# A change to a kernel

A Trainium2 kernel in raw Bass. Each change is traced through the code before it is run; then its result is given, and at the end why.

## The inputs

From the reference program:

~~~python
kernel_name = 'mk_perceiver_d2_seqx_r4_f9bd15'
~~~

The reference program's inputs, by name, type and shape:

~~~text
x: float32 [16, 64, 256]
ctx_1024: float32 [16, 256, 256]
L0_xattn_Wv: float32 [256, 256]
L0_xattn_Wk: float32 [256, 256]
L0_xattn_Wq: float32 [256, 256]
L0_xattn_Wo: float32 [256, 256]
L0_xattn_bo: float32 [256]
L0_attn_Wq: float32 [256, 256]
L0_attn_Wk: float32 [256, 256]
L0_attn_Wv: float32 [256, 256]
L0_attn_Wgamma: float32 [256, 16]
L0_attn_Wf1: float32 [256, 16]
L0_attn_Wf2: float32 [16, 256]
L0_attn_Wog1: float32 [256, 16]
L0_attn_Wog2: float32 [16, 256]
L0_attn_norm_w: float32 [256]
L0_attn_Wo: float32 [256, 256]
L0_ffn_wq: float32 [256, 256]
L0_ffn_bq: float32 [256]
L0_ffn_wk: float32 [256, 256]
L0_ffn_bk: float32 [256]
L0_ffn_wv: float32 [256, 256]
L0_ffn_bv: float32 [256]
L0_ffn_wo: float32 [256, 256]
L0_ffn_bo: float32 [256]
L0_ffn_ln1_g: float32 [256]
L0_ffn_ln1_b: float32 [256]
L0_ffn_ln2_g: float32 [256]
L0_ffn_ln2_b: float32 [256]
L0_ffn_wr: float32 [256, 8]
L0_ffn_w1: float32 [8, 256, 1024]
L0_ffn_b1: float32 [8, 1024]
L0_ffn_w2: float32 [8, 1024, 256]
L0_ffn_b2: float32 [8, 256]
L1_xattn_w_proj: float32 [256, 256]
L1_xattn_b_proj: float32 [256]
L1_attn_W_DQ: float32 [256, 64]
L1_attn_W_UQ: float32 [64, 256]
L1_attn_W_QR: float32 [64, 128]
L1_attn_W_DKV: float32 [256, 64]
L1_attn_W_UK: float32 [64, 256]
L1_attn_W_UV: float32 [64, 256]
L1_attn_W_KR: float32 [256, 8]
L1_attn_W_O: float32 [256, 256]
L1_ffn_W_base: float32 [256, 256]
L1_ffn_b_base: float32 [256]
L1_ffn_W_enc: float32 [8, 256, 64]
L1_ffn_b_enc: float32 [8, 64]
L1_ffn_W_dec: float32 [8, 64, 256]
L1_ffn_b_dec: float32 [8, 256]
L1_ffn_W_down: float32 [8, 256, 64]
L1_ffn_b_down: float32 [8, 64]
L1_ffn_W_up: float32 [8, 64, 256]
L1_ffn_b_up: float32 [8, 256]
L1_ffn_connected_idx: int32 [8]
~~~

## The kernel

This version passes the check below. Parts that the changes do not touch are left out, as marked.

~~~python
from contextlib import ExitStack
import concourse.bass as bass
from concourse import mybir
ALU = mybir.AluOpType
ACT = mybir.ActivationFunctionType
F32 = mybir.dt.float32
BF16 = mybir.dt.bfloat16
I32 = mybir.dt.int32
U32 = mybir.dt.uint32
AX = mybir.AxisListType
P = 128
B = 16
T = 64
S = 256
D = 256
H = 16
HD = D // H
KD = D // P
TOK = B * T
NT = TOK // P
HH = H // KD
VA = HD + 1
EPS = 1e-5
ONE = 1
FP32_EPS = 2.0 ** -23
DROPOUT = 0.2
class Scope:
# ... lines 28 to 30 left out
    def __init__(self, nc, stage):
        self.nc, self.stage, self.stack, self.sems = nc, stage, ExitStack(), []
# ... lines 33 to 35 left out
    def __exit__(self, *why):
        Scope.ended += self.sems
        return self.stack.__exit__(*why)
    def sb(self, name, shape, dtype=F32):
        return self.stack.enter_context(self.nc.sbuf_tensor(f"{self.stage}_{name}", shape, dtype))
    def ps(self, name, shape, dtype=F32):
        return self.stack.enter_context(self.nc.psum_tensor(f"{self.stage}_{name}", shape, dtype))
    def sem(self, name):
        self.sems.append(Scope.pool.pop(0))
        return self.sems[-1]
    def gather_sem(self, name):
        return Scope.whole.enter_context(self.nc.semaphore(f"{self.stage}_{name}"))
    def block(self):
        ended, Scope.ended = Scope.ended, []
        nums = sorted(sem.num for sem in ended)
# ... lines 51 to 56 left out
        for sem in ended:
            self.nc.sync.sem_inc(sem, ONE)
        Scope.pool += ended
        return self.nc.Block()
POOL = 96
def start_semaphores(nc, stack):
    Scope.pool, Scope.ended = [stack.enter_context(nc.semaphore(f"pooled{i}")) for i in range(POOL)], []
    Scope.whole = stack
    for sem in Scope.pool:
        nc.gpsimd.sem_inc(sem, ONE)
class Steps:
    def __init__(self, eng, sem, start=0):
        self.eng, self.sem, self.start, self.n = eng, sem, start, 0
    def link(self, ins):
        ins.then_inc(self.sem, 1)
# ... lines 72 to 78 stand in the diff
        self.std = sc.sb(f"{name}_std", [P, NT])
        self.rstd = sc.sb(f"{name}_rstd", [P, NT])
        self.ring = NT if keep is not None else 4
# ... lines 82 to 88 stand in the diff
    def variances(self, dve, g):
        for t in (2 * g, 2 * g + 1):
            dve.wait_ge(self.moments_ready, ONE + t + 1)
            self.nc.vector.bn_aggr(self.meanvar[:, t, :], self.parts[:, t, :]).then_inc(self.var_ready, 1)
    def roots(self, act, g):
        act.wait_ge(self.var_ready, ONE + 2 * g + 2)
        self.nc.scalar.activation(self.std[:, 2 * g:2 * g + 2], self.meanvar[:, 2 * g:2 * g + 2, 1], ACT.Sqrt, bias=self.eps[:, 0:1]).then_inc(self.std_ready, 1)
    def inverses(self, dve, g):
        dve.wait_ge(self.std_ready, ONE + g + 1)
        self.nc.vector.reciprocal(self.rstd[:, 2 * g:2 * g + 2], self.std[:, 2 * g:2 * g + 2]).then_inc(self.rstd_ready, 1)
    def scale(self, dve, t):
        dve.wait_ge(self.rstd_ready, ONE + t // 2 + 1)
        if t >= self.ring:
            dve.wait_ge(self.turned, ONE + t - self.ring + 1)
        self.nc.vector.tensor_scalar(self.rows[:, t % self.ring, :], self.src[:, t, :], self.meanvar[:, t, 0:1], self.rstd[:, t:t + 1], ALU.subtract, ALU.mult).then_inc(self.scaled, 1)
    def turn(self, pe, t):
        pe.wait_ge(self.scaled, ONE + t + 1)
        if t >= 2:
            pe.wait_ge(self.taken, ONE + t - 1)
        for k in range(KD):
            mm = self.nc.tensor.transpose(self.turned_ps[t % 2][:, k, :], self.rows[:, t % self.ring, k * P:(k + 1) * P], self.ident[:, :])
        mm.then_inc(self.turned, 1)
    def take(self, act, t):
        act.wait_ge(self.turned, ONE + t + 1)
        cols = slice(t * P, (t + 1) * P)
        if self.gain is None:
            ins = self.nc.scalar.activation(self.xnT[:, :, cols], self.turned_ps[t % 2][:, 0:KD, :], ACT.Copy)
# ... lines 116 to 118 left out
        ins.then_inc(self.taken, 1)
def norm_project_stage(nc, stage, src, eps, ident, xnT, jobs=(), N=512, gain=None, shift=None, keep=None):
    per, chunks, RING = N // P, TOK // N, 4
    with Scope(nc, stage) as sc:
        normed = Normed(nc, sc, "x", src, eps, ident, xnT, gain, shift, keep)
        acc = [sc.ps(f"acc{j}", [P, 512]) for j in range(RING)]
        acc_mm, acc_read = sc.sem("acc_mm"), sc.sem("acc_read")
        with sc.block() as block:
# ... lines 127 to 140 left out
            def _(pe):
                for t in range(per):
                    normed.turn(pe, t)
                for c in range(chunks):
                    for j in range(max(len(jobs), per)):
                        if j < len(jobs):
                            n = c * len(jobs) + j
                            parts, outs = jobs[j]
                            if j == 0:
                                pe.wait_ge(normed.taken, ONE + per * (c + 1))
# ... lines 151 to 174 left out
def recurrence_projections_stage(nc, stage, X, eps, ident, xnT, W, rows, r, low_f, low_g, gate):
    N = 512
    RING = 4
    same_head = rows["same_head"]
    with Scope(nc, stage) as sc:
        normed = Normed(nc, sc, "x", X, eps, ident, xnT)
        acc = [sc.ps(f"acc{j}", [P, N]) for j in range(RING)]
        n_ps = [sc.ps(f"n_ps{j}", [P, N]) for j in range(KD)]
        (acc_mm, acc_read, k_done, sq_ready, n_mm, n_taken, len_ready, n_ready, unit_ready, a_ready, faded_ready, twice_ready, q_ready) = (sc.sem(n) for n in (
            "acc_mm", "acc_read", "k_done", "sq_ready", "n_mm", "n_taken", "len_ready", "n_ready", "unit_ready", "a_ready", "faded_ready", "twice_ready", "q_ready"))
        def cols(c):
            return slice(c * N, (c + 1) * N)
        def read(c, name):
            return ONE + c * len(RJOBS) + RJOBS.index(name) + 1
        with sc.block() as block:
            @block.vector
            def _(dve):
                def squares(c, m):
                    dve.wait_ge(acc_read, read(c, f"k{m}"))
                    nc.vector.tensor_tensor(r["k"][:, m, cols(c)], r["k"][:, m, cols(c)], r["k_sig"][:, m, cols(c)], ALU.mult).then_inc(k_done, 1)
                    dve.wait_ge(k_done, ONE + KD * c + m + 1)
                    nc.vector.tensor_tensor(r["a"][:, m, cols(c)], r["k"][:, m, cols(c)], r["k"][:, m, cols(c)], ALU.mult).then_inc(sq_ready, 1)
                def lengths(c, m):
                    dve.wait_ge(n_taken, ONE + KD * c + m + 1)
                    nc.vector.tensor_scalar(r["k_sig"][:, m, cols(c)], r["k_sig"][:, m, cols(c)], 1e-12, None, ALU.max).then_inc(len_ready, 1)
                def inverse_lengths(c, m):
                    dve.wait_ge(len_ready, ONE + KD * c + m + 1)
                    nc.vector.reciprocal(r["k_sig"][:, m, cols(c)], r["k_sig"][:, m, cols(c)]).then_inc(n_ready, 1)
                def units(c, m):
                    dve.wait_ge(n_ready, ONE + KD * c + m + 1)
                    nc.vector.tensor_tensor(r["k"][:, m, cols(c)], r["k"][:, m, cols(c)], r["k_sig"][:, m, cols(c)], ALU.mult).then_inc(unit_ready, 1)
                def decays(c, m):
                    dve.wait_ge(unit_ready, ONE + KD * c + m + 1)
                    dve.wait_ge(twice_ready, ONE + KD * c + m + 1)
                    nc.vector.scalar_tensor_tensor(r["a"][:, m, cols(c)], r["k"][:, m, cols(c)], -1.0, r["gamma"][:, m, cols(c)], ALU.mult, ALU.mult).then_inc(a_ready, 1)
# ... lines 210 to 310 left out
def gated_output_stage(nc, stage, history, ident, gate, gated, gain, Wo, X, eps):
    with Scope(nc, stage) as sc:
        normed = Normed(nc, sc, "g", gated, eps, ident, sc.sb("outT", [P, KD, TOK]), gain)
# ... lines 314 to 317 left out
        with sc.block() as block:
# ... lines 319 to 342 left out
            def _(dve):
                def gating(n):
                    m, bh, h4 = units[n]
                    dve.wait_ge(h_mm, ONE + n + 1)
                    cols = slice(m * P + h4 * 4 * HD, m * P + (h4 + 1) * 4 * HD)
                    tiles = slice(bh * 4, bh * 4 + 4)
                    for j in range(2):
                        rows = slice(j * T, (j + 1) * T)
# ... lines 351 to 377 left out
            def _(act):
                for g in range(2):
                    normed.roots(act, g)
                for t in range(NT):
                    if t in (2, 4):
                        normed.roots(act, t // 2 + 1)
                    normed.take(act, t)
def attention_inputs_stage(nc, stage, X, Y, eps, ident, xnT, gain, shift, wq, bq, wk, bk, wv, bv, ones, par, QT, keys, vblk):
    N = 512
    with Scope(nc, stage) as sc:
        first = Normed(nc, sc, "x", X, eps, keep=Y)
        second = Normed(nc, sc, "y", Y, eps, ident, xnT, gain, shift)
# ... lines 390 to 394 left out
            def _(pool):
                nc.gpsimd.memset(vblk[:, :, :, :], 0.0).then_inc(zeroed, 1)
# ... lines 397 to 483 left out
def project_stage(nc, stage, jobs):
    N = 512
    with Scope(nc, stage) as sc:
        RING = 4
        acc = [sc.ps(f"acc{j}", [P, N]) for j in range(RING)]
        acc_mm, acc_read = sc.sem("acc_mm"), sc.sem("acc_read")
        work = [(job, slice(c * N, (c + 1) * N)) for job in jobs for c in range(TOK // N)]
        with sc.block() as block:
            @block.tensor
            def _(pe):
                for n, ((parts, outs), cols) in enumerate(work):
                    if n >= RING:
                        pe.wait_ge(acc_read, ONE + n - RING + 1)
                    for i, (w, src) in enumerate(parts):
                        mm = nc.tensor.matmul(acc[n % RING][0:outs[0][0].shape[0], :], w, src[:, cols], start=(i == 0), stop=(i == len(parts) - 1))
                    mm.then_inc(acc_mm, 1)
            @block.scalar
            def _(act):
                for n, ((parts, outs), cols) in enumerate(work):
                    act.wait_ge(acc_mm, ONE + n + 1)
                    for out, func, bias in outs:
                        ins = nc.scalar.activation(out[:, cols], acc[n % RING][0:out.shape[0], :], func, **({} if bias is None else {"bias": bias}))
                    ins.then_inc(acc_read, 1)
def half_jobs(weights, xnT, outs_of):
    return [([(weights[:, k, m * P:(m + 1) * P], xnT[:, k, :]) for k in range(KD)], outs_of(m)) for m in range(weights.shape[2] // P)]
def recurrence_stage(nc, stage, r, same_head, head_of, diag, history, spare):
    U = 8
# ... lines 511 to 519 left out
        o_ps = sc.ps("o_ps", [P, 8, HH, U])
        par_ps = [sc.ps(f"par_ps{i}", [P, 2 * KD, B, U]) for i in range(2)]
        update = sc.ps("update", [P, KD, B, HD])
        cleared, par_ready, v_ready, o_mm, o_taken = (sc.sem(n) for n in ("cleared", "par_ready", "v_ready", "o_mm", "o_taken"))
# ... lines 524 to 639 left out
            def _(sp):
                for name, tile in tiles.items():
                    src = d[name]
                    if len(tile.shape) == 3 and len(src.shape) == 2:
                        src = src.rearrange("(k p) n -> p k n", p=P)
                    sp.dma_start(tile[tuple(slice(None) for _ in tile.shape)], src).then_inc(loaded, 16)
                sp.wait_ge(loaded, ONE + 16 * len(tiles))
# ... lines 647 to 651 left out
            def _(pool):
                nc.gpsimd.memset(tile, value).then_inc(filled, 1)
# ... lines 654 to 669 left out
        o_ps = sc.ps("o_ps", [P, 2, 2 * KD, T])
# ... lines 671 to 887 left out
def batch_attention_stage(nc, stage, X, QT, KT, vblk, ident, WoT, bo, ones, limit=None, scale=1.0):
# ... lines 889 to 891 left out
    with Scope(nc, stage) as sc:
# ... lines 893 to 901 left out
        o_ps = sc.ps("o_ps", [P, 2, KD, P])
# ... lines 903 to 913 left out
        with sc.block() as block:
            @block.tensor
            def _(pe):
                def scores(u):
                    if u >= 1:
                        pe.wait_ge(shifted_ready, ONE + 4 * u)
                    for i in range(2):
                        for g in range(G):
                            for j in range(2):
                                b = 4 * u + 2 * i + j
                                for r in range(4):
                                    rows = slice(32 * r, 32 * r + 32)
# ... lines 926 to 973 left out
            def _(pool):
                for u in range(NU):
                    for r in range(4):
                        pool.wait_ge(rden_ready, ONE + 4 * u + r + 1)
                        nc.gpsimd.tensor_tensor(of_bank(u, r), of_bank(u, r), rden[u % 2][:, r, :].unsqueeze(2).to_broadcast([P, 8, T]), ALU.mult).then_inc(p_ready, 1)
# ... lines 979 to 1008 left out
            def _(dve):
# ... lines 1010 to 1012 left out
                def shift(u, r):
# ... lines 1014 to 1051 left out
E = 8
# ... lines 1053 to 1056 left out
def routing_stage(nc, stage, hT, wr, upto, all_ones, expert_ids, slot, slot_kept, weight):
    with Scope(nc, stage) as sc:
# ... lines 1059 to 1061 left out
        chosen = sc.sb("chosen", [P, NT, 2])
# ... lines 1063 to 1071 left out
        row = sc.sb("row", [P, NT, 2])
# ... lines 1073 to 1075 left out
        logits_mm, onehot_ready, count_mm, shift_ready, exp_ready, dve_step = (sc.sem(n) for n in ("logits_mm", "onehot_ready", "count_mm", "shift_ready", "exp_ready", "dve_step"))
# ... lines 1077 to 1091 left out
            def _(act):
                act.wait_ge(shift_ready, ONE + 1)
                nc.scalar.activation(expd[:, :, :], shifted[:, :, :], ACT.Exp).then_inc(exp_ready, 1)
                nc.scalar.activation(top2[:, :, :], top2[:, :, :], ACT.Exp).then_inc(exp_ready, 1)
# ... lines 1096 to 1138 left out
            def _(sp):
                for e in range(E):
                    sp.dma_start(buf_d[e * CAP:(e + 1) * CAP, :].rearrange("(c p) d -> p c d", p=P), zeros[:, :].rearrange("p (c d) -> p c d", c=CAP // P)).then_inc(cleared, 16)
            @block.gpsimd
            def _(pool):
                pool.wait_ge(cleared, ONE + 16 * E)
                for t in range(NT):
                    for c in range(2):
                        nc.gpsimd.indirect_dma_start(out=buf_d, out_offset=bass.IndirectOffsetOnAxis(ap=slot_kept[:, t, c:c + 1], axis=0), in_=xn[:, t, :], in_offset=None,
                                                     bounds_check=ROWS - 1, oob_is_err=False).then_inc(scattered, 16)
                pool.wait_ge(scattered, 16 * 2 * NT)
def experts_stage(nc, stage, w1_d, w2_d, buf_d, y_d, w1, w2, w_in, b1, b2, ones, gain, shift, ident):
    with Scope(nc, stage) as sc:
        rows = [sc.sb(f"rows{j}", [P, 2, D]) for j in range(2)]
# ... lines 1153 to 1162 left out
        with sc.block() as block:
# ... lines 1164 to 1227 left out
            def _(dve):
                with dve.Fori(0, E // 2) as two:
                    for j in range(2):
# ... lines 1231 to 1238 left out
                        nc.vector.tensor_scalar(y[j][:, :, :], y_ps[j][:, :, :], 1.0 - DROPOUT, None, ALU.mult).then_inc(y_ready, 1)
def combine_stage(nc, stage, X, Y, y_d, slot, weight):
    RING = 4
    with Scope(nc, stage) as sc:
        got = [sc.sb(f"got{i}", [P, D]) for i in range(RING)]
        got_in = [sc.gather_sem(f"got_in{i}") for i in range(RING)]
        used, dve_step = sc.sem("used"), sc.sem("dve_step")
        with sc.block() as block:
            @block.gpsimd
            def _(pool):
                for n in range(2 * NT):
                    if n >= RING:
                        pool.wait_ge(used, ONE + n - RING + 1)
                    nc.gpsimd.indirect_dma_start(out=got[n % RING][:, :], out_offset=None, in_=y_d,
                                                 in_offset=bass.IndirectOffsetOnAxis(ap=slot[:, n // 2, n % 2:n % 2 + 1], axis=0)).then_inc(got_in[n % RING], 16)
            @block.vector
            def _(dve):
                step = Steps(dve, dve_step)
                step.link(nc.vector.tensor_tensor(X[:, :, :], X[:, :, :], Y[:, :, :], ALU.add))
                for n in range(2 * NT):
                    dve.wait_ge(got_in[n % RING], 16 * (n // RING + 1))
                    dve.wait_ge(used, ONE + n)
                    nc.vector.scalar_tensor_tensor(X[:, n // 2, :], got[n % RING][:, :], weight[:, n // 2, n % 2:n % 2 + 1], X[:, n // 2, :], ALU.mult, ALU.add).then_inc(used, 1)
def value_blocks_stage(nc, stage, srcT, weights, vblk):
    with Scope(nc, stage) as sc:
        y_ps = [sc.ps(f"y_ps{i}", [P, 2, D]) for i in range(NT // 2)]
        y_mm, y_act, y_dve = sc.sem("y_mm"), sc.sem("y_act"), sc.sem("y_dve")
        def take(copy, i, e, done):
            for b in range(2):
                copy(vblk[e * T:(e + 1) * T, 4 * i + b:4 * i + 4:2, :, e * HD:(e + 1) * HD],
                     y_ps[i][b * T:(b + 1) * T, :, :].rearrange("p t (h e d) -> p t h e d", h=HH, e=2)[:, :, :, e, :]).then_inc(done, 1)
        with sc.block() as block:
            @block.tensor
            def _(pe):
                for t in range(NT):
                    nc.tensor.matmul(y_ps[t // 2][:, t % 2, :], srcT[:, t * P:(t + 1) * P], weights[:, :], start=True, stop=True).then_inc(y_mm, 1)
            @block.scalar
            def _(act):
                for i in range(NT // 2):
                    act.wait_ge(y_mm, ONE + 2 * i + 2)
                    take(lambda out, y: nc.scalar.activation(out, y, ACT.Copy), i, 0, y_act)
            @block.vector
            def _(dve):
                for i in range(NT // 2):
                    dve.wait_ge(y_act, ONE + 2 * i + 2)
                    take(nc.vector.tensor_copy, i, 1, y_dve)
G4 = 4
def rotate_stage(nc, stage, Q, Q_swap, K, KR, KR_swap, cos, sin):
    def over_positions(table):
        return table[:, :].unsqueeze(1).to_broadcast([P, B, T])
    def batches(ap):
        return ap.rearrange("p (b t) -> p b t", b=B)
    with Scope(nc, stage) as sc:
        dve_step, pool_step, kr_ready = sc.sem("dve_step"), sc.sem("pool_step"), sc.sem("kr_ready")
        with sc.block() as block:
            @block.vector
            def _(dve):
                step = Steps(dve, dve_step)
                step.link(nc.vector.tensor_tensor(batches(KR[:, :]), batches(KR[:, :]), over_positions(cos), ALU.mult))
                dve.wait_ge(pool_step, ONE + 1)
                step.link(nc.vector.tensor_tensor(KR[:, :], KR[:, :], KR_swap[:, :], ALU.add))
                for g in range(G4):
                    nc.vector.tensor_tensor(K[:, g, :], K[:, g, :], KR[:, :], ALU.add).then_inc(kr_ready, 1)
                    step.link(nc.vector.tensor_tensor(batches(Q[:, g, :]), batches(Q[:, g, :]), over_positions(cos), ALU.mult))
                    dve.wait_ge(pool_step, ONE + g + 2)
                    step.link(nc.vector.tensor_tensor(Q[:, g, :], Q[:, g, :], Q_swap[:, g, :], ALU.add))
            @block.gpsimd
            def _(pool):
                nc.gpsimd.tensor_tensor(batches(KR_swap[:, :]), batches(KR_swap[:, :]), over_positions(sin), ALU.mult).then_inc(pool_step, 1)
                for g in range(G4):
                    nc.gpsimd.tensor_tensor(batches(Q_swap[:, g, :]), batches(Q_swap[:, g, :]), over_positions(sin), ALU.mult).then_inc(pool_step, 1)
# ... lines 1310 to 1439 stand in the diff
        ident = sc.sb("ident", [P, P])
        par4, par16 = (sc.sb(n, [P, 2]) for n in ("par4", "par16"))
        own = sc.sb("own", [P, 2, 2 * HD])
        eps = sc.sb("eps", [P, 1])
        ones = sc.sb("ones", [P, P])
        xnT = sc.sb("xnT", [P, KD, TOK])
        QT = sc.sb("QT", [P, KD, TOK])
        C_WoT = sc.sb("C_WoT", [P, KD, D])
        C_bo = sc.sb("C_bo", [1, D])
        expert_ids = sc.sb("expert_ids", [P, E])
        l0 = sc.stack.enter_context(Scope(nc, "l0"))
        names = ["A_WkT", "A_WvT", "A_WqT", "A_WoT", "R_Wq", "R_Wk", "R_Wv", "R_Wg", "R_Wo", "R_Wf1", "R_Wog1", "B_Wq", "B_Wk", "B_Wv", "B_Wo", "B_wr"]
        W = {n: l0.sb(n, [P, KD, d[n].shape[1]]) for n in names}
        rows = {n: l0.sb(n, list(d[n].shape)) for n in ["A_bo", "R_Wf2", "R_Wog2", "R_gain", "same_head", "head_of", "diag", "B_g1", "B_s1", "B_g2", "B_s2", "B_bq", "B_bk", "B_bv", "B_bo", "B_b2"]}
# ... lines 1454 to 1461 left out
        with sc.block() as block:
            @block.sync
            def _(sp):
                n = 0
                for dst, src in [(X[:, :, :], d["x"].rearrange("(t p) d -> p t d", p=P)), (ident[:, :], d["ident"]), (par4[:, :], d["par4"]), (par16[:, :], d["par16"]), (own[:, :, :], d["own"]), (C_bo[:, :], d["C_bo"]), (C_WoT[:, :, :], d["C_WoT"].rearrange("(k p) n -> p k n", p=P)), (upto[:, :], d["upto"]), (expert_ids[:, :], d["expert_ids"]),
                                 (b1[:, :, :], d["B_b1"].rearrange("p (e f) -> p e f", e=E))] \
                        + [(W[k][:, :, :], d[k].rearrange("(k p) n -> p k n", p=P)) for k in names] + [(rows[k][:, :], d[k]) for k in rows]:
                    sp.dma_start(dst, src).then_inc(loaded, 16)
                    n += 16
                for j in range(2):
                    sp.dma_start(w1[j][:, :, :], d["B_w1"][j].rearrange("(k p) f -> p k f", p=P)).then_inc(w_in[j], 16)
                    sp.dma_start(w2[j][:, :, :], d["B_w2"][j].rearrange("(k p) f -> p k f", p=P)).then_inc(w_in[j], 16)
                sp.wait_ge(loaded, n)
            @block.vector
            def _(dve):
                nc.vector.memset(eps[:, :], EPS).then_inc(cst, 1)
                nc.vector.memset(ones[:, :], 1.0).then_inc(cst, 1)
                nc.vector.memset(all_ones[:, :], 1.0).then_inc(cst, 1)
        def dump(X=X):
            stored = sc.sem("stored")
            with sc.block() as block:
                @block.sync
                def _(sp):
                    sp.dma_start(out.rearrange("(t p) d -> p t d", p=P), X[:, :, :]).then_inc(stored, 16)
                    sp.wait_ge(stored, ONE + 16)
# ... lines 1487 to 1502 left out
        with Scope(nc, "ffn") as fs:
            Y = fs.sb("Y", [P, NT, D])
# ... lines 1505 to 1529 left out
        with Scope(nc, "mla") as ms:
            def weight(name, shape):
                return ms.sb(name, shape)
            small = {n: ms.sb(n, shape) for n, shape in dict(D_low=[P, KD, P], D_KR=[P, KD, 2 * P], D_UQ=[P, 2 * G4 * P], D_UK=[P, G4 * P], D_UV=[P, D], D_WO=[P, KD, D],
                                                              D_cos=[P, T], D_sin=[P, T], D_limit=[P, T]).items()}
            w_loaded = ms.sem("loaded")
            lowT = ms.sb("lowT", [P, TOK])
            Q, Q_swap, K = (ms.sb(n, [P, G4, TOK]) for n in ("Q", "Q_swap", "K"))
            KR, KR_swap = (ms.sb(n, [P, TOK]) for n in ("KR", "KR_swap"))
            vals = ms.sb("vals", [P, B, HH, 2 * HD])
            load_stage(nc, "l8", small, d, w_loaded)
            fill_stage(nc, "f8", vals[:, :, :, :], 0.0)
            norm_project_stage(nc, "n8", X, eps, ident, xnT, half_jobs(small["D_low"], xnT, lambda m: [(lowT[:, :], ACT.Copy, None)])
                               + half_jobs(small["D_KR"], xnT, lambda m: [((KR, KR_swap)[m][:, :], ACT.Copy, None)]))
            project_stage(nc, "p9", [([(small["D_UQ"][:, i * P:(i + 1) * P], lowT)], [((Q, Q_swap)[i // G4][:, i % G4, :], ACT.Copy, None)]) for i in range(2 * G4)]
                          + [([(small["D_UK"][:, i * P:(i + 1) * P], lowT)], [(K[:, i, :], ACT.Copy, None)]) for i in range(G4)])
            value_blocks_stage(nc, "p10", lowT, small["D_UV"], vals)
            rotate_stage(nc, "p11", Q, Q_swap, K, KR, KR_swap, small["D_cos"], small["D_sin"])
            batch_attention_stage(nc, "a3", X, Q, K, vals, ident, small["D_WO"], None, ones, limit=small["D_limit"], scale=float(1 / (HD + HD // 2) ** 0.5))
        if STOP == 5:
            return dump()
        with Scope(nc, "ada") as fs:
            small = {n: fs.sb(n, shape) for n, shape in dict(F_enc=[P, KD, NA * R], F_down=[P, KD, NA * R], F_dec=[P, N2, D], F_up=[P, N2, D], F_base=[P, KD, D], F_benc=[P, N2], F_bdown=[P, N2],
                                                              F_bdec=[P, KD, NA], F_bup=[P, KD, NA], F_bbase=[P, KD]).items()}
# ... lines 1554 to 1571 stand in the diff
    import concourse.bacc as bacc
    from concourse.bass_utils import run_bass_kernel_spmd
    f = {k: np.asarray(v) for k, v in inputs.items()}
    p = np.arange(P)
    a = {
        "x": f["x"].reshape(TOK, D),
        "ctxT": f["ctx_1024"].transpose(0, 2, 1),
        "ident": np.eye(P, dtype=np.float32),
        **{name: (p[:, None] // HD % 2 == np.arange(2)).astype(np.float32) / over for name, over in (("par4", 4), ("par16", 16))},
        "own": np.tile((np.arange(2)[:, None] == np.arange(2 * HD) // HD).astype(np.float32), (P, 1, 1)),
        "A_WqT": f["L0_xattn_Wq"].T, "A_WkT": f["L0_xattn_Wk"].T, "A_WvT": f["L0_xattn_Wv"].T, "A_WoT": f["L0_xattn_Wo"].T,
# ... lines 1583 to 1587 left out
        "upto": np.triu(np.ones((P, P))).astype("bfloat16"), "expert_ids": np.tile(np.arange(E, dtype=np.float32), (P, 1)),
# ... lines 1589 to 1611 left out
    a |= {
# ... lines 1613 to 1623 left out
        "F_bbase": f["L1_ffn_b_base"].reshape(KD, P).T, "F_connected": np.tile(f["L1_ffn_connected_idx"], (P, 1)),
# ... lines 1625 to 1635 left out
~~~

## The check

Each version is built for the chip and then run in the instruction-level simulator with its race detector on. The run must end, and the outputs must be finite and agree with the reference within bounds. A version can fail by a data race, a semaphore race, a deadlock, NaN or inf, wrong values, a read of memory that it has not written, or a refusal by the build. The simulator fills memory that was never written with NaN and refuses most reads of bytes that still belong to an earlier tile.

## Change 1, to the kernel above

~~~diff
--- before.py
+++ after.py
@@ -72,7 +72,7 @@
         self.n += 1
         self.eng.wait_ge(self.sem, ONE + self.start + self.n)
 class Normed:
-    def __init__(self, nc, sc, name, src, eps, ident=None, xnT=None, gain=None, shift=None, keep=None):
+    def __init__(self, nc, sc, name, src, eps, ident=None, xnT=None, gain=None, shift=None, keep=None, turned_ps=None):
         self.nc, self.src, self.eps, self.ident, self.xnT, self.gain, self.shift = nc, src, eps, ident, xnT, gain, shift
         self.parts = sc.sb(f"{name}_parts", [P, NT, 6])
         self.meanvar = sc.sb(f"{name}_meanvar", [P, NT, 2])
@@ -82,7 +82,7 @@
         self.rows = keep if keep is not None else sc.sb(f"{name}_rows", [P, self.ring, D])
         self.moments_ready, self.var_ready, self.std_ready, self.rstd_ready, self.scaled = (sc.sem(f"{name}_{n}") for n in ("moments_ready", "var_ready", "std_ready", "rstd_ready", "scaled"))
         if xnT is not None:
-            self.turned_ps = [sc.ps(f"{name}_turned{j}", [P, 2 * KD, P]) for j in range(2)]
+            self.turned_ps = turned_ps if turned_ps is not None else [sc.ps(f"{name}_turned{j}", [P, 2 * KD, P]) for j in range(2)]
             self.turned, self.taken = sc.sem(f"{name}_turned"), sc.sem(f"{name}_taken")
     def moments(self, dve, t):
         self.nc.vector.bn_stats(self.parts[:, t, :], self.src[:, t, :]).then_inc(self.moments_ready, 1)
@@ -1310,130 +1310,224 @@
 NA = 8
 R = 64
 N2 = NA // 2
-def losses_stage(nc, stage, xnT, encT, w_dec, b_dec, loss):
+def adapters_stage(nc, stage, X, eps, ident, ones, xnT, small, adapter_ids, out_d):
     N = 512
-    work = [(n, m, c) for n2 in range(N2) for m in range(KD) for c in range(TOK // N) for n in (2 * n2, 2 * n2 + 1)]
+    CH = TOK // N
     RING = 4
+    groups = [(c, n4, m) for c in range(CH) for n4 in range(2) for m in range(KD)]
+    results = [(c, m) for c in range(CH) for m in range(KD)]
     with Scope(nc, stage) as sc:
+        recon = [sc.ps(f"recon{i}", [P, N]) for i in range(RING)]
+        acc = [sc.ps(f"acc{i}", [P, N]) for i in range(2)]
+        sums_ps = [sc.ps(f"sums_ps{i}", [P, N]) for i in range(2)]
+        normed = Normed(nc, sc, "x", X, eps, ident, xnT, turned_ps=[bank[:, :].rearrange("p (k t) -> p k t", t=P) for bank in recon[2:4]])
+        encT, midT = (sc.sb(n, [P, N2, TOK]) for n in ("encT", "midT"))
         diff = [sc.sb(f"diff{i}", [P, N]) for i in range(RING)]
-        square = [sc.sb(f"square{i}", [P, N]) for i in range(RING)]
-        r_ps = [sc.ps(f"r_ps{i}", [P, N]) for i in range(RING)]
-        r_mm, diff_ready, square_ready, sum_ready = (sc.sem(n) for n in ("r_mm", "diff_ready", "square_ready", "sum_ready"))
-        with sc.block() as block:
-            @block.tensor
-            def _(pe):
-                for i, (n, m, c) in enumerate(work):
-                    if i >= RING:
-                        pe.wait_ge(diff_ready, ONE + i - RING + 1)
-                    rows = slice(n % 2 * R, (n % 2 + 1) * R)
-                    nc.tensor.matmul(r_ps[i % RING][:, :], w_dec[rows, n // 2, m * P:(m + 1) * P], encT[rows, n // 2, c * N:(c + 1) * N], start=True, stop=True).then_inc(r_mm, 1)
-            @block.vector
-            def _(dve):
-                def total(i):
-                    n, m, c = work[i]
-                    dve.wait_ge(square_ready, ONE + i + 1)
-                    bs = slice(c * (N // T), (c + 1) * (N // T))
-                    nc.vector.tensor_reduce(loss[:, n, m, bs], square[i % RING][:, :].rearrange("p (b t) -> p b t", t=T), AX.X, ALU.add).then_inc(sum_ready, 1)
-                for i, (n, m, c) in enumerate(work):
-                    dve.wait_ge(r_mm, ONE + i + 1)
-                    if i >= RING:
-                        dve.wait_ge(square_ready, ONE + i - RING + 1)
-                    nc.vector.scalar_tensor_tensor(diff[i % RING][:, :], r_ps[i % RING][:, :], b_dec[:, m, n:n + 1], xnT[:, m, c * N:(c + 1) * N], ALU.add, ALU.subtract).then_inc(diff_ready, 1)
-                    if i >= 2:
-                        total(i - 2)
-                total(len(work) - 2)
-                total(len(work) - 1)
-            @block.scalar
-            def _(act):
-                for i in range(len(work)):
-                    act.wait_ge(diff_ready, ONE + i + 1)
-                    if i >= RING:
-                        act.wait_ge(sum_ready, ONE + i - RING + 1)
-                    nc.scalar.activation(square[i % RING][:, :], diff[i % RING][:, :], ACT.Square).then_inc(square_ready, 1)
-def choose_stage(nc, stage, loss, ones, adapter_ids, connected, b_up, b_base, pick, pick_rows, bias):
-    with Scope(nc, stage) as sc:
-        total = sc.sb("total", [P, NA, B])
-        least = sc.sb("least", [P, B])
-        chosen = sc.sb("chosen", [P, B])
-        connected_f = sc.sb("connected_f", [P, NA])
+        square = [sc.sb(f"square{i}", [P, N]) for i in range(2 * RING)]
+        loss = sc.sb("loss", [P, 2, B])
+        ids, connected_f = (sc.sb(n, [P, NA]) for n in ("ids", "connected_f"))
+        below = sc.sb("below", [P, NA])
+        least, least_id, chosen = (sc.sb(n, [P, B]) for n in ("least", "least_id", "chosen"))
+        score, match, pick = (sc.sb(n, [P, NA, B]) for n in ("score", "match", "pick"))
+        pick_rows = sc.sb("pick_rows", [P, N2, B])
         work = sc.sb("work", [P, KD, B, NA])
-        l_ps = sc.ps("l_ps", [P, NA, KD, B])
-        l_mm, dve_step = sc.sem("l_mm"), sc.sem("dve_step")
+        bias = sc.sb("bias", [P, KD, B])
+        outT = sc.sb("outT", [P, KD, TOK])
+        (job_mm, job_read, r_mm, diff_ready, square_ready, sums_mm, sums_read, loss_ready, l_mm, chain, rows_ready, picked_dve, picked_pool, o_mm, o_ready, stored) = (sc.sem(n) for n in (
+            "job_mm", "job_read", "r_mm", "diff_ready", "square_ready", "sums_mm", "sums_read", "loss_ready", "l_mm", "chain", "rows_ready", "picked_dve", "picked_pool", "o_mm", "o_ready", "stored"))
+        jobs = [("enc", c, j) for c in range(CH) for j in range(N2)] + [("down", c, j) for c in range(CH) for j in range(N2)]
+        l_view = sums_ps[0][:, 0:NA * B].rearrange("p (j b) -> p j b", b=B)
+        def cols(c):
+            return slice(c * N, (c + 1) * N)
+        def read(name, c, j):
+            return ONE + jobs.index((name, c, j)) + 1
         def by_adapter(row):
             return row[:, :].unsqueeze(2).to_broadcast([P, NA, B])
         def by_batch(row):
             return row[:, :].unsqueeze(1).to_broadcast([P, NA, B])
+        def midcols(c, j):
+            return midT[:, j, cols(c)].rearrange("p (b t) -> p b t", t=T)
+        def pickcols(c, j):
+            return pick_rows[:, j, c * (N // T):(c + 1) * (N // T)].unsqueeze(2).to_broadcast([P, N // T, T])
         with sc.block() as block:
             @block.tensor
             def _(pe):
-                nc.tensor.matmul(l_ps[:, :, :, :], ones[:, :], loss[:, :, :, :], start=True, stop=True).then_inc(l_mm, 1)
+                def job(name, c, j):
+                    n = jobs.index((name, c, j))
+                    if n >= 2:
+                        pe.wait_ge(job_read, ONE + n - 1)
+                    for k in range(KD):
+                        mm = nc.tensor.matmul(acc[n % 2][:, :], small["F_" + name][:, k, j * P:(j + 1) * P], xnT[:, k, cols(c)], start=(k == 0), stop=(k == KD - 1))
+                    mm.then_inc(job_mm, 1)
+                def reconstructions(g):
+                    c, n4, m = groups[g]
+                    for i in range(4):
+                        n, j = 4 * n4 + i, 2 * n4 + i // 2
+                        if i % 2 == 0:
+                            pe.wait_ge(job_read, read("enc", c, j))
+                        if g >= 1:
+                            pe.wait_ge(diff_ready, ONE + 4 * (g - 1) + i + 1)
+                        elif i >= 2:
+                            pe.wait_ge(normed.taken, ONE + NT)
+                        rows = slice(n % 2 * R, (n % 2 + 1) * R)
+                        nc.tensor.matmul(recon[i][:, :], small["F_dec"][rows, j, m * P:(m + 1) * P], encT[rows, j, cols(c)], start=True, stop=True).then_inc(r_mm, 1)
+                def column_sums(g):
+                    c, n4, m = groups[g]
+                    if m == 0 and c >= 1:
+                        pe.wait_ge(sums_read, ONE + 2 * (c - 1) + n4 + 1)
+                    for i in range(4):
+                        pe.wait_ge(square_ready, ONE + 4 * g + i + 1)
+                        mm = nc.tensor.matmul(sums_ps[n4][32 * i:32 * i + 32, :], ones[:, 0:32], square[(4 * g + i) % (2 * RING)][:, :], start=(m == 0), stop=(m == KD - 1))
+                    mm.then_inc(sums_mm, 1)
+                def losses():
+                    pe.wait_ge(sums_read, ONE + 2 * CH)
+                    for i in range(4):
+                        mm = nc.tensor.matmul(sums_ps[0][:, 2 * B * i:2 * B * (i + 1)], ident[:, 32 * i:32 * i + 1].to_broadcast([P, P]), loss[:, :, :], start=True, stop=True)
+                    mm.then_inc(l_mm, 1)
+                def base(i):
+                    c, m = results[i]
+                    pe.wait_ge(diff_ready, ONE + 4 * len(groups))
+                    for k in range(KD):
+                        nc.tensor.matmul(recon[i][:, :], small["F_base"][:, k, m * P:(m + 1) * P], xnT[:, k, cols(c)], start=(k == 0), stop=False)
+                    for t in range(N // P):
+                        nc.tensor.matmul(recon[i][:, t * P:(t + 1) * P], X[:, c * (N // P) + t, m * P:(m + 1) * P], ident[:, :], start=False, stop=False)
+                def up(i):
+                    c, m = results[i]
+                    for j in (0, 2, 1, 3):
+                        pe.wait_ge(*((picked_dve, ONE + 2 * c + j + 1) if j < 2 else (picked_pool, ONE + 2 * c + j - 1)))
+                        mm = nc.tensor.matmul(recon[i][:, :], small["F_up"][:, j, m * P:(m + 1) * P], midT[:, j, cols(c)], start=False, stop=(j == 3))
+                    mm.then_inc(o_mm, 1)
+                for t in range(4):
+                    normed.turn(pe, t)
+                pe.wait_ge(normed.taken, ONE + 4)
+                for j in range(N2):
+                    job("enc", 0, j)
+                    normed.turn(pe, 4 + j)
+                for g in range(len(groups)):
+                    reconstructions(g)
+                    if g >= 1:
+                        column_sums(g - 1)
+                    if g < N2:
+                        job("enc", 1, g)
+                column_sums(len(groups) - 1)
+                job("down", 0, 0)
+                losses()
+                for j in range(1, N2):
+                    job("down", 0, j)
+                base(0)
+                base(1)
+                for j in range(N2):
+                    job("down", 1, j)
+                base(2)
+                base(3)
+                for i in range(len(results)):
+                    up(i)
+            @block.scalar
+            def _(act):
+                def take_job(name, c, j):
+                    n = jobs.index((name, c, j))
+                    act.wait_ge(job_mm, ONE + n + 1)
+                    nc.scalar.activation((encT if name == "enc" else midT)[:, j, cols(c)], acc[n % 2][:, :], ACT.Relu, bias=small["F_benc" if name == "enc" else "F_bdown"][:, j:j + 1]).then_inc(job_read, 1)
+                def squares(g):
+                    for i in range(4 * g, 4 * g + 4):
+                        act.wait_ge(diff_ready, ONE + i + 1)
+                        if g >= 2:
+                            act.wait_ge(sums_mm, ONE + g - 1)
+                        nc.scalar.activation(square[i % (2 * RING)][:, :], diff[i % RING][:, :], ACT.Square).then_inc(square_ready, 1)
+                for g in range(NT // 2):
+                    normed.roots(act, g)
+                for t in range(4):
+                    normed.take(act, t)
+                for j in range(N2):
+                    take_job("enc", 0, j)
+                    normed.take(act, 4 + j)
+                for g in range(len(groups)):
+                    squares(g)
+                    if g < N2:
+                        take_job("enc", 1, g)
+                for c in range(CH):
+                    for j in range(N2):
+                        take_job("down", c, j)
             @block.vector
             def _(dve):
-                step = Steps(dve, dve_step)
+                def differences(g):
+                    c, n4, m = groups[g]
+                    for i in range(4):
+                        dve.wait_ge(r_mm, ONE + 4 * g + i + 1)
+                        if g >= 1:
+                            dve.wait_ge(square_ready, ONE + 4 * (g - 1) + i + 1)
+                        nc.vector.scalar_tensor_tensor(diff[i][:, :], recon[i][:, :], small["F_bdec"][:, m, 4 * n4 + i:4 * n4 + i + 1], xnT[:, m, cols(c)], ALU.add, ALU.subtract).then_inc(diff_ready, 1)
+                def batch_sums(c, n4):
+                    dve.wait_ge(sums_mm, ONE + 4 * c + 2 * n4 + 2)
+                    nc.vector.tensor_reduce(loss[:, n4, c * (N // T):(c + 1) * (N // T)], sums_ps[n4][:, :].rearrange("p (b t) -> p b t", t=T), AX.X, ALU.add).then_inc(sums_read, 1)
+                def pick_columns(c, j):
+                    dve.wait_ge(job_read, read("down", c, j))
+                    nc.vector.tensor_tensor(midcols(c, j), midcols(c, j), pickcols(c, j), ALU.mult).then_inc(picked_dve, 1)
+                def result(i):
+                    c, m = results[i]
+                    dve.wait_ge(o_mm, ONE + i + 1)
+                    bs = slice(c * (N // T), (c + 1) * (N // T))
+                    nc.vector.tensor_tensor(outT[:, m, cols(c)].rearrange("p (b t) -> p b t", t=T), recon[i][:, :].rearrange("p (b t) -> p b t", t=T),
+                                            bias[:, m, bs].unsqueeze(2).to_broadcast([P, N // T, T]), ALU.add).then_inc(o_ready, 1)
+                for g in range(NT // 2 + 1):
+                    if g < NT // 2:
+                        normed.moments(dve, 2 * g)
+                        normed.moments(dve, 2 * g + 1)
+                    if g >= 1:
+                        normed.inverses(dve, g - 1)
+                    if g < NT // 2:
+                        normed.variances(dve, g)
+                    if g >= 1:
+                        normed.scale(dve, 2 * g - 2)
+                        normed.scale(dve, 2 * g - 1)
+                step = Steps(dve, chain)
+                in_order = connected_f[:, :].rearrange("p (i q) -> p i q", q=2)
+                step.link(nc.vector.tensor_copy(ids[:, :].rearrange("p (i q) -> p i q", q=2), adapter_ids[:, :].rearrange("p (q i) -> p i q", q=2)))
+                step.link(nc.vector.tensor_copy(in_order, small["F_connected"][:, :].rearrange("p (q i) -> p i q", q=2)))
+                step.link(nc.vector.tensor_scalar(below[:, :], connected_f[:, :], 0.0, float(NA), ALU.is_lt, ALU.mult))
+                step.link(nc.vector.tensor_tensor(connected_f[:, :], connected_f[:, :], below[:, :], ALU.add))
+                step.link(nc.vector.tensor_scalar(connected_f[:, :], connected_f[:, :], 0.0, NA - 1.0, ALU.max, ALU.min))
+                for g, (c, n4, m) in enumerate(groups):
+                    differences(g)
+                    if g >= 2 and m == 0:
+                        batch_sums(*groups[g - 2][0:2])
+                batch_sums(CH - 1, 1)
                 dve.wait_ge(l_mm, ONE + 1)
-                step.link(nc.vector.tensor_copy(total[:, :, :], l_ps[:, :, 0, :]))
-                step.link(nc.vector.tensor_tensor(total[:, :, :], total[:, :, :], l_ps[:, :, 1, :], ALU.add))
-                step.link(nc.vector.tensor_reduce(least[:, :], total[:, :, :].rearrange("p n b -> p b n"), AX.X, ALU.min))
-                step.link(nc.vector.tensor_tensor(total[:, :, :], total[:, :, :], by_batch(least), ALU.is_gt))
-                step.link(nc.vector.tensor_scalar(total[:, :, :], total[:, :, :], float(NA), None, ALU.mult))
-                step.link(nc.vector.tensor_tensor(total[:, :, :], total[:, :, :], by_adapter(adapter_ids), ALU.add))
-                step.link(nc.vector.tensor_reduce(chosen[:, :], total[:, :, :].rearrange("p n b -> p b n"), AX.X, ALU.min))
-                step.link(nc.vector.tensor_copy(connected_f[:, :], connected[:, :]))
-                step.link(nc.vector.tensor_scalar(least[:, 0:NA], connected_f[:, :], 0.0, float(NA), ALU.is_lt, ALU.mult))
-                step.link(nc.vector.tensor_tensor(connected_f[:, :], connected_f[:, :], least[:, 0:NA], ALU.add))
-                step.link(nc.vector.tensor_scalar(connected_f[:, :], connected_f[:, :], 0.0, NA - 1.0, ALU.max, ALU.min))
-                step.link(nc.vector.tensor_tensor(pick[:, :, :], by_adapter(adapter_ids), by_batch(chosen), ALU.is_equal))
-                step.link(nc.vector.tensor_tensor(pick[:, :, :], pick[:, :, :], by_adapter(connected_f), ALU.mult))
-                step.link(nc.vector.tensor_reduce(chosen[:, :], pick[:, :, :].rearrange("p n b -> p b n"), AX.X, ALU.add))
-                step.link(nc.vector.tensor_tensor(pick[:, :, :], by_adapter(adapter_ids), by_batch(chosen), ALU.is_equal))
+                step.link(nc.vector.tensor_reduce(least[:, :], l_view.rearrange("p j b -> p b j"), AX.X, ALU.min))
+                step.link(nc.vector.tensor_tensor(score[:, :, :], l_view, by_batch(least), ALU.is_gt))
+                step.link(nc.vector.scalar_tensor_tensor(score[:, :, :], score[:, :, :], float(NA), by_adapter(ids), ALU.mult, ALU.add))
+                step.link(nc.vector.tensor_reduce(least_id[:, :], score[:, :, :].rearrange("p j b -> p b j"), AX.X, ALU.min))
+                step.link(nc.vector.tensor_tensor(match[:, :, :], by_adapter(ids), by_batch(least_id), ALU.is_equal))
+                step.link(nc.vector.tensor_tensor(match[:, :, :], match[:, :, :], by_adapter(connected_f), ALU.mult))
+                step.link(nc.vector.tensor_reduce(chosen[:, :], match[:, :, :].rearrange("p j b -> p b j"), AX.X, ALU.add))
                 for i in range(2):
                     rows = slice(i * R, (i + 1) * R)
-                    step.link(nc.vector.tensor_copy(pick_rows[rows, :, :], pick[rows, i::2, :]))
+                    nc.vector.tensor_tensor(pick_rows[rows, :, :], adapter_ids[rows, i::2].unsqueeze(2).to_broadcast([R, N2, B]), chosen[rows, :].unsqueeze(1).to_broadcast([R, N2, B]), ALU.is_equal).then_inc(rows_ready, 1)
+                dve.wait_ge(rows_ready, ONE + 2)
+                pick_columns(0, 0)
+                pick_columns(0, 1)
+                step.link(nc.vector.tensor_tensor(pick[:, :, :], by_adapter(adapter_ids), by_batch(chosen), ALU.is_equal))
                 for m in range(KD):
-                    step.link(nc.vector.tensor_tensor(work[:, m, :, :], pick[:, :, :].rearrange("p n b -> p b n"), b_up[:, m, :].unsqueeze(1).to_broadcast([P, B, NA]), ALU.mult))
+                    step.link(nc.vector.tensor_tensor(work[:, m, :, :], pick[:, :, :].rearrange("p n b -> p b n"), small["F_bup"][:, m, :].unsqueeze(1).to_broadcast([P, B, NA]), ALU.mult))
                 step.link(nc.vector.tensor_reduce(bias[:, :, :], work[:, :, :, :], AX.X, ALU.add))
-                step.link(nc.vector.tensor_tensor(bias[:, :, :], bias[:, :, :], b_base[:, :].unsqueeze(2).to_broadcast([P, KD, B]), ALU.add))
-def adapted_stage(nc, stage, X, xnT, midT, pick_rows, bias, w_base, w_up, ident, outT, out_d):
-    N = 512
-    work = [(m, c) for c in range(TOK // N) for m in range(KD)]
-    with Scope(nc, stage) as sc:
-        o_ps = [sc.ps(f"o_ps{i}", [P, N]) for i in range(len(work))]
-        picked, o_mm, o_ready, stored = (sc.sem(n) for n in ("picked", "o_mm", "o_ready", "stored"))
-        with sc.block() as block:
+                step.link(nc.vector.tensor_tensor(bias[:, :, :], bias[:, :, :], small["F_bbase"][:, :].unsqueeze(2).to_broadcast([P, KD, B]), ALU.add))
+                pick_columns(1, 0)
+                pick_columns(1, 1)
+                for i in range(len(results)):
+                    result(i)
             @block.gpsimd
             def _(pool):
-                for j in range(N2):
-                    mid = midT[:, j, :].rearrange("p (b t) -> p b t", b=B)
-                    nc.gpsimd.tensor_tensor(mid, mid, pick_rows[:, j, :].unsqueeze(2).to_broadcast([P, B, T]), ALU.mult).then_inc(picked, 1)
-            @block.tensor
-            def _(pe):
-                def first(i, m, c):
-                    for k in range(KD):
-                        nc.tensor.matmul(o_ps[i][:, :], w_base[:, k, m * P:(m + 1) * P], xnT[:, k, c * N:(c + 1) * N], start=(k == 0), stop=False)
-                    for t in range(N // P):
-                        nc.tensor.matmul(o_ps[i][:, t * P:(t + 1) * P], X[:, c * (N // P) + t, m * P:(m + 1) * P], ident[:, :], start=False, stop=False)
-                def second(i, m, c):
-                    for j in range(N2):
-                        pe.wait_ge(picked, ONE + j + 1)
-                        mm = nc.tensor.matmul(o_ps[i][:, :], w_up[:, j, m * P:(m + 1) * P], midT[:, j, c * N:(c + 1) * N], start=False, stop=(j == N2 - 1))
-                    mm.then_inc(o_mm, 1)
-                for i, (m, c) in enumerate(work):
-                    first(i, m, c)
-                for i, (m, c) in enumerate(work):
-                    second(i, m, c)
-            @block.vector
-            def _(dve):
-                for i, (m, c) in enumerate(work):
-                    dve.wait_ge(o_mm, ONE + i + 1)
-                    bs = slice(c * (N // T), (c + 1) * (N // T))
-                    nc.vector.tensor_tensor(outT[:, m, c * N:(c + 1) * N].rearrange("p (b t) -> p b t", t=T), o_ps[i][:, :].rearrange("p (b t) -> p b t", t=T),
-                                            bias[:, m, bs].unsqueeze(2).to_broadcast([P, N // T, T]), ALU.add).then_inc(o_ready, 1)
+                pool.wait_ge(rows_ready, ONE + 2)
+                for c in range(CH):
+                    for j in (2, 3):
+                        pool.wait_ge(job_read, read("down", c, j))
+                        nc.gpsimd.tensor_tensor(midcols(c, j), midcols(c, j), pickcols(c, j), ALU.mult).then_inc(picked_pool, 1)
             @block.sync
             def _(sp):
-                for i, (m, c) in enumerate(work):
+                for i, (c, m) in enumerate(results):
                     sp.wait_ge(o_ready, ONE + i + 1)
-                    sp.dma_start(out_d[m * P:(m + 1) * P, c * N:(c + 1) * N], outT[:, m, c * N:(c + 1) * N]).then_inc(stored, 16)
-                sp.wait_ge(stored, ONE + 16 * len(work))
+                    sp.dma_start(out_d[m * P:(m + 1) * P, cols(c)], outT[:, m, cols(c)]).then_inc(stored, 16)
+                sp.wait_ge(stored, ONE + 16 * len(results))
 def model(nc, d, out):
     with Scope(nc, "all") as sc:
         X = sc.sb("X", [P, NT, D])
@@ -1554,18 +1648,8 @@
             connected = fs.sb("connected", [P, NA], I32)
             small["F_connected"] = connected
             w_loaded = fs.sem("loaded")
-            encT, midT = (fs.sb(n, [P, N2, TOK]) for n in ("encT", "midT"))
-            loss = fs.sb("loss", [P, NA, KD, B])
-            pick = fs.sb("pick", [P, NA, B])
-            pick_rows = fs.sb("pick_rows", [P, N2, B])
-            bias = fs.sb("bias", [P, KD, B])
-            outT = fs.sb("outT", [P, KD, TOK])
             load_stage(nc, "l12", small, d, w_loaded)
-            norm_project_stage(nc, "n12", X, eps, ident, xnT, half_jobs(small["F_enc"], xnT, lambda j: [(encT[:, j, :], ACT.Relu, small["F_benc"][:, j:j + 1])])
-                               + half_jobs(small["F_down"], xnT, lambda j: [(midT[:, j, :], ACT.Relu, small["F_bdown"][:, j:j + 1])]))
-            losses_stage(nc, "p13", xnT, encT, small["F_dec"], small["F_bdec"], loss)
-            choose_stage(nc, "p14", loss, ones, expert_ids, connected, small["F_bup"], small["F_bbase"], pick, pick_rows, bias)
-            adapted_stage(nc, "p15", X, xnT, midT, pick_rows, bias, small["F_base"], small["F_up"], ident, outT, out)
+            adapters_stage(nc, "p13", X, eps, ident, ones, xnT, small, expert_ids, out)
 STOP = 6
 def kernel(**inputs):
     import numpy as np
~~~

### Trace

1. Hunks in order.
- `Normed` gains a `turned_ps` parameter. If it is given, no transpose banks are allocated.
- `losses_stage`, `choose_stage` and `adapted_stage` go, and `adapters_stage` replaces them. It has PSUM `recon` x4, `acc` x2, `sums_ps` x2, with `turned_ps` as views of `recon[2:4]`. It has 16 own semaphores plus seven from `Normed`, and new SBUF `square` x8, `loss`, `ids`, `below`, `score`, `match` and others.
- `model` drops the outer buffers and calls the one stage in place of `norm_project_stage` and the three others.

2. Space. Each PSUM tile is 512 fp32, one 2 KiB bank: 4 + 2 + 2 = 8 of 8. The views have shape [P, 4, 128], so `[:, k, :]` and `[:, 0:KD, :]` index properly. SBUF growth is small: `encT`, `midT` and `outT` only move, and `square` doubles to 16 KiB. By the printed shapes the "ada" tiles come to about 90 KiB, against about 89 KiB for "mla" before its attention stage adds more. 23 semaphores come from a pool of 96, though other holders are partly unseen.

3. Can the norm prologue lock? DVE at g=3 runs `variances(3)` before `scale(4)`, so ACT's four `roots` all finish with no take. `scale(4)` needs turned 1, `scale(6)` needs turned 3, and `turn(2)` needs taken 1, which is `take(0)`, available by then. `scale(7)` needs turned 4, and `turn(3)` needs taken 2. The prologue moves.

4. PE then waits `normed.taken, ONE + 4` and alternates `job("enc", 0, j)` with `turn(pe, 4 + j)`; ACT alternates `take_job` and `take` in the same order. Job 2 waits job_read 1, job 3 waits 2; turn 7 waits taken 6, which is `take(5)`. Job 0 reads only xnT columns 0..511, covered by takes 0..3. No cycle.

5. Does the first reconstruction overwrite a transpose still being read? g=0, i=0,1 write `recon[0]` and `recon[1]`, never transposed into. i=2,3 run `elif i >= 2: pe.wait_ge(normed.taken, ONE + NT)`, so all eight takes are done. That line closes it, and it also orders xnT's second half for later groups.

6. Group loop. For g>=1, `recon[i]` waits diff_ready 4(g-1)+i+1, the read of the previous group. `diff[i]` waits square_ready 4(g-1)+i+1. `square` has eight slots: `squares(2)` writes slots 0..3 and waits sums_mm 1, which is `column_sums(0)`, issued after `reconstructions(1)`. At g=4, job_read ONE+5 (enc,1,0) was taken after `squares(0)`. At g=6, (enc,1,2) and (enc,1,3) were issued after groups 2 and 3. Last, `column_sums(7)` follows the loop and gives sums_mm 8.

7. Do the sums banks get reused early? Group g = 4c+2·n4+m. `batch_sums` runs at g=2 (sums_mm 2), g=4 (4), g=6 (6) and at the end (8), raising sums_read 1..4. `column_sums(4)` waits sums_read 1 and `column_sums(6)` waits 2. DVE blocked at g=2 on sums_mm 2 needs `column_sums(1)`, which PE reaches after `reconstructions(2)`; that needs only diff group 1. The wait is satisfiable. While DVE reads one sums bank, PE writes the other.

8. Accumulation bits. Four groups are open in one sums bank, at partitions 0, 32, 64 and 96, `start=(m == 0)`. The Trainium skill's PSUM page says the clear covers bank × 32-partition quadrants, so quadrants stay independent. The column tiles 0/32/64/96 are legal by its TensorE page. Reconstruction uses row tiles 0 and 64, each matmul with its own bank.

9. Losses. `losses` waits sums_read ONE+4, so DVE has left `sums_ps[0]` and every `loss` byte is written on all 128 partitions. The broadcast identity column picks row 32i: columns 32i..32i+31 hold (n4, b) for adapter 4·n4+i. All four use start=True; clearing bits leaves the data, and nothing accumulates afterwards. The moving operand is [P,2,B] against a flat 32-column output. The counts agree; whether the builder wants equal ranks is not printed.

10. Is the order of adapters kept? Position 2i+n4 holds adapter 4·n4+i. `ids` is viewed "(i q)" and filled from "(q i)", so position 2i+q gets adapter 4q+i; `connected_f` the same. Losers get +8, the least id wins ties, and the match selects the connected index. `pick_rows` then compares with unpermuted `adapter_ids[rows, i::2]`, adapter 2j+i, which is the row layout of `F_up`. The values agree with the old chain.

11. DVE hazards: each chain step is a `link` with its own wait. The two `pick_rows` writes raise rows_ready, and DVE and Pool both wait ONE+2. Both inputs of the second start at partition 64, the same quadrant. The score compare has one PSUM input. Pool touches only SBUF.

12. Mid columns. Down jobs have indices 8..15; `job` 8 waits job_read 7. DVE scales j=0,1 and Pool j=2,3, each after `read("down", c, j)`. In `up`, j=0,2,1,3 for c=1 wait picked_dve 3, picked_pool 3, picked_dve 4, picked_pool 4. Those are exactly the multiplies. DVE's `pick_columns(1, 0)` needs job 12, issued after `base(1)`, which waits only diff_ready 32. No cycle with `up`, which comes after all jobs.

13. Output. `base(i)` starts `recon[i]` over the whole bank, adds X through `ident`, and `up` ends with stop at j=3. `result(i)` waits o_mm i+1 and reads its own bank while PE writes a different one. `bias` was linked. `stored` is awaited only at the total, 64.

14. No place fails. The riskiest new access is the transposes sharing `recon[2:4]`, closed by `pe.wait_ge(normed.taken, ONE + NT)`. What remains open is an unseen builder check on operand shapes, in the loss broadcast. The forecast is a pass.

Verdict before the run: it passes the check (chance of passing: 85 in 100).

### Result

The version passed the check. It also gave the right result on a Trainium2 chip.

## Why change 1 passed

A near version failed with a data race:

~~~text
PsumBankConflict: PSUM bank conflict (core 0): PE WRITE(p13_sums_ps0) and the earlier PE WRITE(p13_sums_ps0) both use PSUM bank 6, partitions 0-31, and nothing orders them: the earlier instruction is PE instruction #5091 and engine PE is only synchronized with PE instructions through #5088. PSUM collision: two Tensor Engine matmuls from different row tiles (stationary operands at SBUF partitions 0 and 32, tiling mode 32x128) write the same PSUM bank quadrant (partitions 0-127 and 0-127) without ordering. The PE array runs different row tiles of one tiling mode concurrently; on trn2 this is NRT error 1004 (PSUM_COLLISION) at 4 or more fp32 columns per matmul and silently wrong sums at 1-2 col [cut]
~~~

From that version to this one:

~~~diff
--- before.py
+++ after.py
@@ -1383,5 +1383,5 @@
                     pe.wait_ge(sums_read, ONE + 2 * CH)
                     for i in range(4):
-                        mm = nc.tensor.matmul(sums_ps[0][:, 2 * B * i:2 * B * (i + 1)], ones[32 * i:32 * i + 1, :], loss[32 * i:32 * i + 1, :, :], start=True, stop=True)
+                        mm = nc.tensor.matmul(sums_ps[0][:, 2 * B * i:2 * B * (i + 1)], ident[:, 32 * i:32 * i + 1].to_broadcast([P, P]), loss[:, :, :], start=True, stop=True)
                     mm.then_inc(l_mm, 1)
                 def base(i):
~~~

The easiest break is in `losses`. Its four matmuls go back to back into one bank, `sums_ps[0]`, with no wait between them. The TensorE queue starts and completes matmuls in program order, but the Trainium skill's PSUM page says different row tiles may not access one bank at the same time, and that software must order them.

The near version picked a loss row by slicing partitions: `ones[32 * i:32 * i + 1, :]` with `loss[32 * i:32 * i + 1, :, :]`. Each trip then had another row tile. The message names stationary operands at partitions 0 and 32, so the pair is likely i=0 and i=1. Their outputs are different columns, 0..31 and 32..63, but the rule is by bank and quadrant.

This version picks the row by value: `ident[:, 32 * i:32 * i + 1].to_broadcast([P, P])` against `loss[:, :, :]`. All four stationary operands cover all 128 partitions, so there is one row position. Every partition of `loss` is written, since `column_sums` fills all four quadrants.

Elsewhere the 64-row reconstructions go to separate banks. A bank is reused by the same `n % 2` after `diff_ready`; `base` follows `ONE + 4 * len(groups)`.

The trace in hindsight. The pass was reached without the question that decides the near version: step 9 checks columns, clears and row selection for the four loss matmuls, but never asks which row tiles share `sums_ps[0]`. Step 8 asks it for reconstruction only, rightly finding a bank per matmul.

Step 14 names the transposes in `recon[2:4]` as riskiest; the `normed.taken` wait does close that, in step 5. The open doubt of steps 9 and 14, a [P,2,B] moving operand against 32 flat columns, is settled: the build took it. Step 2's semaphore and space totals rested partly on unseen holders; the build settles them.

To carry over. When several matmuls of one tiling mode write the same quadrant of one PSUM bank with no wait or explicit drain between them, check that their stationary operands do not start in different row tiles; disjoint output columns do not separate them.
